# A change to a kernel

A Trainium2 kernel in raw Bass. Each change is traced through the code before it is run; then its result is given, and at the end why.

## The inputs

The reference program's inputs, by name, type and shape:

~~~text
x: float32 [6250, 160]
src: int32 [200000]
dst: int32 [200000]
edge_attr_10: float32 [200000, 10]
edge_attr_4: float32 [200000, 4]
edge_attr_64: float32 [200000, 64]
node_vec1: float32 [6250, 1]
node_vec1_n2: float32 [6250, 1]
node_vec1_n3: float32 [6250, 1]
L0_gnn_Ws_sc_a: float32 [64, 64]
L0_gnn_Wv_sc_a: float32 [32, 32]
L0_gnn_Ws_sc_c: float32 [64, 64]
L0_gnn_Wv_sc_c: float32 [32, 32]
L0_gnn_Ws_l1_a: float32 [64, 64]
L0_gnn_Wv_l1_a: float32 [32, 32]
L0_gnn_Ws_l1_c: float32 [64, 64]
L0_gnn_Wv_l1_c: float32 [32, 32]
L0_gnn_W_fc1: float32 [10, 100]
L0_gnn_W_fc2: float32 [100, 192]
L0_gnn_Ws_l2_a: float32 [96, 96]
L0_gnn_Wv_l2_a: float32 [96, 96]
L0_gnn_Ws_l2_c: float32 [96, 96]
L0_gnn_Wv_l2_c: float32 [96, 96]
L0_gnn_Ws_l3: float32 [96, 64]
L0_gnn_Wv_l3: float32 [96, 32]
L1_gnn_lin1_ws: float32 [64, 64]
L1_gnn_lin1_wv: float32 [32, 32]
L1_gnn_fc_w1: float32 [64, 64]
L1_gnn_fc_w2: float32 [64, 224]
L1_gnn_sc_ws: float32 [64, 96]
L1_gnn_sc_wv: float32 [32, 32]
L1_gnn_lin2_ws: float32 [96, 96]
L1_gnn_lin2_wv: float32 [128, 32]
~~~

## The kernel

This version passes the check below. Parts that the changes do not touch are left out, as marked.

~~~python
from contextlib import ExitStack
import numpy as np
import concourse.bass as bass
from concourse import mybir
F32 = mybir.dt.float32
I32 = mybir.dt.int32
ALU = mybir.AluOpType
ACT = mybir.ActivationFunctionType
P = 128
NODES, EDGES = 6250, 200000
S, V = 64, 32
V3 = 3 * V
D = V3 + S
NB0, H0 = 10, 100
NB1, H1 = 64, 64
MID = 96
S1 = 96
TPU, UPB = 5, 2
NBODY = 5
NT = TPU * UPB * NBODY
NPAD = NT * P
assert NPAD > NODES and (TPU * UPB) % 2 == 0
TPG = 4
GE = TPG * P
GPB = 4
BODIES = -(-EDGES // (GE * GPB))
G = BODIES * GPB
EPAD = G * GE
T = G * TPG
WIN = 40
assert WIN == 40 and all(((n >> 3) * 205) >> 10 == n // WIN for n in range(NPAD))
SUMW = NPAD + WIN
GQ = 4
GP = G // GQ
assert GP * GQ == G and GP <= P
TAB = 4
EXTRA_BITS = 8
assert NPAD // WIN - 1 < 1 << EXTRA_BITS
WPITCH = 256
WARM_UP = 5
HALF = NT // 2
GAP, ROW = 82, 164
MEAN, VAR = 80, 81
AHEAD = 2
GATHERED = 16 * TPG
C_S, C_X = float(np.sin(np.pi / 8)), float(np.cos(np.pi / 8))
INV_NN = 0.25
EPS = 1e-5
R3, R2 = 1 / float(np.sqrt(3)), 1 / float(np.sqrt(2))
class Layer:
    def __init__(self, index):
        self.index = index
        self.wn = 192 if index == 0 else 256
        self.used = 320 if index == 0 else 512
        self.act_scales = 3 if index == 0 else 4
        self.tiles_per_product = 1 if index == 0 else 2
        self.kin = NB0 if index == 0 else 2 * NB1
        self.hid = H0 if index == 0 else 2 * H1
        self.group_cols = GE // self.tiles_per_product
        self.silu_scale = 1.0 if index == 0 else 1 / float(np.sqrt(NB1))
def kept_tensors(nc, ctx):
    w = {}
    for name, shape, dt in (
        ("fc1_0", [P, H0], F32), ("fc2_0", [H0, 192], F32), ("fc1_1", [P, P], F32), ("fc2_1", [P, 256], F32),
        ("node_s0", [P, 384], F32), ("node_v0", [P, 384], F32), ("node_s1", [P, 160], F32), ("node_v1", [P, 192], F32),
        ("out0", [P, 256], F32), ("out1", [P, 384], F32), ("ident", [P, P], F32), ("iota", [P, WIN], F32),
        ("attr", [P, NT, 3], F32), ("masked", [P, NT, 2], F32), ("table", [1, G, TAB], I32),
        ("dst_rel", [P, T + AHEAD * TPG], F32), ("rs", [P, NT], F32), ("ars", [P, NT], F32),
    ):
        w[name] = ctx.enter_context(nc.sbuf_tensor("k_" + name, shape, dt))
    w["index"] = [ctx.enter_context(nc.sbuf_tensor(f"k_index{q}", [P, 2 * TPG], I32)) for q in range(2)]
    return w
def features(row):
    return row.rearrange("p (h n) -> p h n", n=GAP)[:, :, 0:MEAN]
def halves(row):
    return row.rearrange("p (h n) -> p h n", n=MEAN)
def at_least(engine, sem, value):
    if not (isinstance(value, int) and value <= 0):
        engine.wait_ge(sem, value)
def setup_phase(nc, d, w, sums):
    with ExitStack() as ctx:
        def sb(name, shape, dt=F32):
            return ctx.enter_context(nc.sbuf_tensor(name, shape, dt))
        def sem(name):
            return ctx.enter_context(nc.semaphore(name))
        CHUNKS = (0, 2, 6, 14, 22, 30, 40, NT)
        STORES = (0, 10, 20, 30, 40, 46, NT)
        BATCH, RING = 10, 2
        PIECES, BY_ACT = 8, 2
        BANKS, IDENTITIES = 5, 10
        x_v, x_s = sb("s_xv", [P, NPAD]), sb("s_xs", [P, NPAD // 2])
        l2, l3 = sb("s_l2", [MID, 4, P]), sb("s_l3", [MID, S + V])
        dst_by_group = sb("dst_by_group", [GP, GQ, GE], I32)
        lo_f, hi_f, span_f, extra_f, part_sum = (sb(n, [GP, GQ]) for n in ("lo_f", "hi_f", "span_f", "extra_f", "part_sum"))
        total = sb("total", [GP, 1])
        span_i, lo_i = sb("span_i", [GP, GQ], I32), sb("lo_i", [GP, GQ], I32)
        entries = sb("entries", [GP, GQ, TAB], I32)
        earlier = sb("earlier", [GP, GP])
        zero = sb("zero", [P, 1])
        minus = sb("minus", [P, 2, P])
        lo_all = sb("lo_all", [P, G], I32)
        dst_tile = sb("dst_tile_i", [P, T], I32)
        iota_i = sb("iota_i", [P, WIN], I32)
        part_a = [sb(f"part_a{b}", [P, D]) for b in range(4)]
        h0 = sb("h0", [P, RING * BATCH, D])
        ps_out = ctx.enter_context(nc.psum_tensor("ps_out", [P, 512], F32))
        ps_before = ctx.enter_context(nc.psum_tensor("ps_before", [P, 512], F32))
        ps_centre = ctx.enter_context(nc.psum_tensor("ps_centre", [P, 512], F32))
        ps_node = [ctx.enter_context(nc.psum_tensor(f"s_psn{b}", [P, 512], F32)) for b in range(BANKS)]
        node_in, attr_in, weights_in, l_in = (sem(n) for n in ("node_in", "attr_in", "weights_in", "l_in"))
        x_in = [sem(f"s_x_in{c}") for c in range(len(CHUNKS) - 1)]
        dst_in, dtile_in, index_in = sem("dst_in"), sem("dtile_in"), sem("s_index_in")
        padded = sem("padded")
        identity, iota_made, earlier_made, zero_made, minus_made = (
            sem(n) for n in ("identity", "iota_made", "earlier_made", "zero_made", "minus_made"))
        out0_done, out0_cleared, scaled = (sem(n) for n in ("out0_done", "out0_cleared", "scaled"))
        low, grp, totalled, counted = (sem(n) for n in ("low", "grp", "totalled", "counted"))
        lo_out, lo_in, tab_out, tab_in = (sem(n) for n in ("lo_out", "lo_in", "tab_out", "tab_in"))
        node_mm, part_ready, h_ready = (sem(n) for n in ("s_node_mm", "s_part_ready", "s_h_ready"))
        h_out = [sem(f"s_h_out{r}") for r in range(RING)]
        centre_mm, centred = sem("centre_mm"), sem("centred")
        rel_made, made = sem("rel_made"), sem("made")
        block = ctx.enter_context(nc.Block())
        SCALES = (
            ("node_s0", 256, 384, C_S), ("node_v0", 192, 384, C_S),
            ("fc2_0", 0, 160, INV_NN), ("fc2_0", 160, 192, INV_NN * R3),
            ("fc2_1", 0, 160, INV_NN / 8), ("fc2_1", 160, 192, INV_NN / 8 * R3), ("fc2_1", 192, 224, INV_NN / 8 * R2),
            ("fc2_1", 224, 256, -INV_NN / 8 * R2),
            ("out1", 0, 256, 0.5 / float(np.sqrt(128))), ("out1", 256, 384, 1 / float(np.sqrt(96))),
        )
        CENTRED_SCALES = (("node_s1", 0, 160, 1 / 8), ("node_v1", 0, V3, 1 / float(np.sqrt(V))),
                          ("node_v1", V3, 2 * V3, 0.5 / float(np.sqrt(V))))
        OTHERS = ("fc1_0", "fc2_0", "fc1_1", "fc2_1", "node_s1", "node_v1", "out1")
        def tile_of(k):
            return k // 2 + HALF * (k % 2)
        @block.sync
        def _(sp):
            def load(c):
                a, b = CHUNKS[c] * P, CHUNKS[c + 1] * P
                sp.dma_start(x_v[0:V3, a:b], d["xT_v"][:, a:b]).then_inc(x_in[c], 16)
                sp.dma_start(x_s[:, a // 2:b // 2], d["xT_s"][:, a // 2:b // 2]).then_inc(x_in[c], 16)
            def store(c):
                a, b = STORES[c], STORES[c + 1]
                sp.wait_ge(h_ready, b)
                at = a % (RING * BATCH)
                for odd in range(2):
                    first, last = tile_of(a + odd), tile_of(b - 2 + odd) + 1
                    sp.dma_start(d["table0"][first * P:last * P, :].rearrange("(k p) n -> p k n", p=P),
                                 h0[:, at + odd:at + b - a:2, :]).then_inc(h_out[a // BATCH % RING], 16)
            load(0)
            sp.dma_start(w["node_v0"][:, :], d["node_v0"]).then_inc(node_in, 16)
            for c in range(1, 4):
                load(c)
            sp.dma_start(dst_by_group[:, :, :], d["dst_by_group"]).then_inc(dst_in, 16)
            for c in range(4, len(CHUNKS) - 1):
                load(c)
            for name in OTHERS:
                sp.dma_start(w[name][:, :], d[name]).then_inc(weights_in, 16)
            sp.dma_start(dst_tile[:, :], d["dst_tile"]).then_inc(dtile_in, 16)
            sp.dma_start(l2[:, :, :], d["l2"]).then_inc(l_in, 16)
            sp.dma_start(l3[:, :], d["l3"]).then_inc(l_in, 16)
            for q in range(2):
                sp.dma_start(w["index"][q][:, :], d["src"][:, 2 * TPG * q:2 * TPG * (q + 1)]).then_inc(index_in, 16)
            for c in range(len(STORES) - 1):
                store(c)
                if STORES[c + 1] == 30:
                    sp.wait_ge(low, 2)
                    sp.dma_start(d["lo_dram"].rearrange("(p q) -> p q", q=GQ), lo_i[:, :]).then_inc(lo_out, 16)
                if STORES[c + 1] == 40:
                    sp.wait_ge(lo_out, 16)
                    sp.dma_start(lo_all[:, :], d["lo_dram"].rearrange("(a g) -> a g", a=1).broadcast_to([P, G])).then_inc(lo_in, 16)
                    sp.wait_ge(grp, 12)
                    sp.dma_start(d["tab_dram"].rearrange("(p q) c -> p q c", q=GQ), entries[:, :, :]).then_inc(tab_out, 16)
                if STORES[c + 1] == 46:
                    sp.wait_ge(tab_out, 16)
                    sp.dma_start(w["table"][:, :, :], d["tab_dram"].rearrange("(a g) c -> a g c", a=1)).then_inc(tab_in, 16)
            for r in range(RING):
                sp.wait_ge(h_out[r], 32 * sum(a // BATCH % RING == r for a in STORES[:-1]))
            sp.wait_ge(tab_in, 16)
            sp.wait_ge(index_in, 32)
        @block.gpsimd
        def _(pool):
            nc.gpsimd.memset(w["ident"][:, :], 0.0).then_inc(made, 1)
            nc.gpsimd.memset(zero[:, :], 0.0).then_inc(zero_made, 1)
            nc.gpsimd.memset(minus[:, :, :], 0.0).then_inc(made, 1)
            nc.gpsimd.memset(earlier[:, :], 1.0).then_inc(made, 1)
            pool.wait_ge(made, 3)
            nc.gpsimd.affine_select(out=w["ident"][:, :], in_=w["ident"][:, :], compare_op=ALU.not_equal, fill=1.0,
                                    base=0, pattern=[[-1, P]], channel_multiplier=1).then_inc(identity, 1)
            nc.gpsimd.affine_select(out=earlier[:, :], in_=earlier[:, :], compare_op=ALU.is_ge, fill=0.0,
                                    base=-1, pattern=[[1, GP]], channel_multiplier=-1).then_inc(earlier_made, 1)
            nc.gpsimd.memset(minus[:, 0, MEAN:MEAN + 1], -1.0).then_inc(minus_made, 1)
            nc.gpsimd.memset(minus[:, 1, MEAN - 34:MEAN - 33], -1.0).then_inc(minus_made, 1)
            nc.gpsimd.iota(iota_i[:, :], [[1, WIN]], base=0, channel_multiplier=0).then_inc(iota_made, 1)
            step = SUMW // PIECES
            for c in range(BY_ACT, PIECES):
                nc.gpsimd.memset(sums[:, :, c * step:(c + 1) * step], 0.0)
        @block.scalar
        def _(act):
            act.dma_start(w["node_s0"][:, :], d["node_s0"]).then_inc(node_in, 16)
            act.dma_start(w["attr"][:, :, :], d["attr"]).then_inc(attr_in, 16)
            act.wait_ge(zero_made, 1)
            step = SUMW // PIECES
            for c in range(BY_ACT):
                nc.scalar.activation(sums[:, :, c * step:(c + 1) * step],
                                     zero[:, :].unsqueeze(1).broadcast_to([P, 4, step]), ACT.Copy)
            act.wait_ge(attr_in, 16)
            def part(k):
                act.wait_ge(node_mm, k + 1)
                at_least(act, h_ready, k - 3)
                nc.scalar.activation(part_a[k % 4][:, :], ps_node[k % BANKS][:, 0:D], ACT.Copy,
                                     scale=w["attr"][:, tile_of(k), 0:1]).then_inc(part_ready, 1)
            def scale(name, c0, c1, factor):
                nc.scalar.activation(w[name][:, c0:c1], w[name][:, c0:c1], ACT.Copy, scale=factor).then_inc(scaled, 1)
            for k in range(NT):
                part(k)
                if k == 24:
                    act.wait_ge(weights_in, 16 * len(OTHERS))
                    act.wait_ge(node_in, 32)
                if k >= 24 and k % 2 == 0 and k // 2 - 12 < len(SCALES):
                    scale(*SCALES[k // 2 - 12])
            act.wait_ge(out0_cleared, 1)
            act.wait_ge(out0_done, 1)
            nc.scalar.activation(w["out0"][:, 0:P].rearrange("p (k n) -> p k n", k=2)[:, :, 0:V],
                                 ps_out[:, 0:2 * V].rearrange("p (k n) -> p k n", k=2), ACT.Copy, scale=C_X).then_inc(scaled, 1)
            nc.scalar.activation(w["out0"][:, P:2 * P], ps_out[:, 2 * V:192], ACT.Copy, scale=C_X).then_inc(scaled, 1)
            act.wait_ge(centred, 2)
            for entry in CENTRED_SCALES:
                scale(*entry)
            act.wait_ge(scaled, len(SCALES) + len(CENTRED_SCALES) + 2)
        @block.tensor
        def _(pe):
            pe.wait_ge(identity, 1)
            for c in range(IDENTITIES):
                nc.tensor.matmul(ps_out[:, 0:P], w["ident"][:, :], w["ident"][:, :], start=True, stop=True)
            pe.wait_ge(node_in, 32)
            def project(k):
                if k in CHUNKS:
                    pe.wait_ge(padded, CHUNKS.index(k) + 1)
                    pe.wait_ge(x_in[CHUNKS.index(k)], 32)
                at_least(pe, h_ready, k - BANKS + 1)
                out = ps_node[k % BANKS][:, 0:2 * D].rearrange("p (a n) -> p a n", a=2)
                nc.tensor.matmul(out[:, :, S:D], x_v[:, k * P:(k + 1) * P], w["node_v0"][:, 0:192], start=True, stop=True)
                nc.tensor.matmul(out[:, :, 0:S], x_s[:, k // 2 * P:(k // 2 + 1) * P], w["node_s0"][:, P * (k % 2):P * (k % 2) + P],
                                 start=True, stop=True).then_inc(node_mm, 1)
            def count_extras():
                pe.wait_ge(earlier_made, 1)
                pe.wait_ge(totalled, 1)
                nc.tensor.matmul(ps_before[0:GP, 0:1], earlier[:, :], total[:, :], start=True, stop=True).then_inc(counted, 1)
            def centre():
                pe.wait_ge(weights_in, 16 * len(OTHERS))
                pe.wait_ge(minus_made, 2)
                nc.tensor.matmul(ps_centre[:, 0:192], minus[:, 0, :], w["node_v1"][:, :], start=True, stop=True)
                nc.tensor.matmul(ps_centre[:, 192:352], minus[:, 1, :], w["node_s1"][:, :], start=True, stop=True).then_inc(centre_mm, 1)
            def fold_out0():
                pe.wait_ge(l_in, 32)
                for k in range(2):
                    nc.tensor.matmul(ps_out[:, V * k:V * k + V], l2[:, k, :], l3[:, S:S + V], start=True, stop=True)
                for k in range(2):
                    c0 = 2 * V + S * k
                    last = nc.tensor.matmul(ps_out[:, c0:c0 + S], l2[:, 2 + k, :], l3[:, 0:S], start=True, stop=True)
                last.then_inc(out0_done, 1)
            for k in range(NT):
                project(k)
                if k == 35:
                    count_extras()
                if k == 41:
                    centre()
                if k == 44:
                    fold_out0()
        @block.vector
        def _(dve):
            def add_c(k):
                dve.wait_ge(part_ready, k + 1)
                if k % BATCH == 0 and k >= RING * BATCH:
                    dve.wait_ge(h_out[k // BATCH % RING], 32 * (k // BATCH // RING))
                nc.vector.scalar_tensor_tensor(
                    out=h0[:, k % (RING * BATCH), :], in0=ps_node[k % BANKS][:, D:2 * D], scalar=w["attr"][:, tile_of(k), 1:2],
                    in1=part_a[k % 4][:, :], op0=ALU.mult, op1=ALU.add).then_inc(h_ready, 1)
            def small():
                nc.vector.memset(w["out0"][:, :], 0.0).then_inc(out0_cleared, 1)
                nc.vector.memset(w["dst_rel"][:, T:T + AHEAD * TPG], 0.0)
            def lowest():
                dve.wait_ge(dst_in, 16)
                nc.vector.tensor_reduce(lo_f[:, :], dst_by_group[:, :, :], mybir.AxisListType.X, ALU.min).then_inc(low, 1)
            def lowest_kept():
                dve.wait_ge(low, 1)
                nc.vector.tensor_scalar(lo_i[:, :], lo_f[:, :], float(NPAD - 1), None, ALU.min).then_inc(low, 1)
            def highest():
                nc.vector.tensor_reduce(hi_f[:, :], dst_by_group[:, :, :], mybir.AxisListType.X, ALU.max).then_inc(grp, 1)
            def spans():
                dve.wait_ge(grp, 1)
                nc.vector.scalar_tensor_tensor(out=span_f[:, :], in0=hi_f[:, :], scalar=float(NPAD - 1), in1=lo_f[:, :],
                                               op0=ALU.min, op1=ALU.subtract).then_inc(grp, 1)
                dve.wait_ge(grp, 2)
                nc.vector.tensor_scalar(span_i[:, :], span_f[:, :], 0.0, None, ALU.max).then_inc(grp, 1)
            def extras():
                dve.wait_ge(grp, 3)
                nc.vector.tensor_scalar(span_i[:, :], span_i[:, :], 3, None, ALU.arith_shift_right).then_inc(grp, 1)
                dve.wait_ge(grp, 4)
                nc.vector.tensor_scalar(span_i[:, :], span_i[:, :], 205, None, ALU.mult).then_inc(grp, 1)
                dve.wait_ge(grp, 5)
                nc.vector.tensor_scalar(entries[:, :, 1], span_i[:, :], 10, None, ALU.arith_shift_right).then_inc(grp, 1)
            def totals():
                dve.wait_ge(grp, 6)
                nc.vector.tensor_copy(extra_f[:, :], entries[:, :, 1]).then_inc(grp, 1)
                dve.wait_ge(low, 2)
                nc.vector.scalar_tensor_tensor(out=entries[:, :, 0], in0=lo_i[:, :], scalar=float(1 << EXTRA_BITS),
                                               in1=entries[:, :, 1], op0=ALU.mult, op1=ALU.add)
                dve.wait_ge(grp, 7)
                nc.vector.tensor_reduce(total[:, :], extra_f[:, :], mybir.AxisListType.X, ALU.add).then_inc(totalled, 1)
                nc.vector.memset(part_sum[:, 0:1], 0.0).then_inc(grp, 1)
                nc.vector.memset(entries[:, :, 3], 0)
            def partial(q):
                dve.wait_ge(grp, 8 + q)
                nc.vector.tensor_tensor(part_sum[:, q + 1:q + 2], part_sum[:, q:q + 1], extra_f[:, q:q + 1], ALU.add).then_inc(grp, 1)
            def table_entries():
                dve.wait_ge(grp, 11)
                dve.wait_ge(counted, 1)
                nc.vector.tensor_tensor(entries[:, :, 2], part_sum[:, :], ps_before[0:GP, 0:1].broadcast_to([GP, GQ]),
                                        ALU.add).then_inc(grp, 1)
            def add_centre():
                dve.wait_ge(centre_mm, 1)
                nc.vector.tensor_tensor(w["node_v1"][:, :], w["node_v1"][:, :], ps_centre[:, 0:192], ALU.add).then_inc(centred, 1)
                nc.vector.tensor_tensor(w["node_s1"][:, :], w["node_s1"][:, :], ps_centre[:, 192:352], ALU.add).then_inc(centred, 1)
            def relative():
                dve.wait_ge(lo_in, 16)
                dve.wait_ge(dtile_in, 16)
                nc.vector.scalar_tensor_tensor(
                    out=w["dst_rel"][:, 0:T].rearrange("p (g t) -> p g t", t=TPG),
                    in0=dst_tile[:, :].rearrange("p (g t) -> p g t", t=TPG), scalar=float(NPAD - 1),
                    in1=lo_all[:, :].unsqueeze(2).broadcast_to([P, G, TPG]), op0=ALU.min, op1=ALU.subtract).then_inc(rel_made, 1)
            for c in range(len(CHUNKS) - 1):
                nc.vector.memset(x_v[V3:P, CHUNKS[c] * P:CHUNKS[c + 1] * P], 0.0).then_inc(padded, 1)
            dve.wait_ge(attr_in, 16)
            for k in range(NT):
# ... lines 337 to 363 left out
def edge_phase(nc, d, w, sums, nodes, layer):
    L = layer.index
    table_dram = d[f"table{L}"]
    BASE_LOADS = 32 if L == 0 else 16
    with ExitStack() as ctx:
        def sb(name, shape, dt=F32):
            return ctx.enter_context(nc.sbuf_tensor(f"e{L}_{name}", shape, dt))
        def psum(name, shape):
            return ctx.enter_context(nc.psum_tensor(f"e{L}_{name}", shape, F32))
        def sem(name):
            return ctx.enter_context(nc.semaphore(f"e{L}_{name}"))
        index, dst_rel = w["index"], w["dst_rel"]
        attr = [sb(f"attr{q}", [P, 2 * TPG, 6]) for q in range(2)]
# ... lines 377 to 408 left out
        def _(sp):
            def load(i, q):
                tiles = bass.ds((2 * i + q) * (2 * TPG), 2 * TPG)
                if not isinstance(i, int):
                    for j in (2 * q, 2 * q + 1):
                        sp.wait_ge(gathered[j], GATHERED * i)
                    sp.dma_start(index[q][:, :], d["src"][:, tiles]).then_inc(index_in[q], 16)
                    sp.wait_ge(hid_done, GPB * i - GPB + 2 * q + 2)
                cols = 2 * layer.group_cols
                if L == 0 and isinstance(i, int):
                    sp.wait_ge(zeroed, 2)
                sp.dma_start(inputs[q][0:layer.kin, :], d[f"inputs{L}"][:, bass.ds((2 * i + q) * cols, cols)]).then_inc(inputs_in[q], 16)
                if not isinstance(i, int):
                    sp.wait_ge(sum_done, GPB * i - GPB + 2 * q + 2)
                sp.dma_start(attr[q][:, :, :], d["edge_attr"][:, tiles, :]).then_inc(attr_in[q], 16)
            def load_base(i):
                if not isinstance(i, int):
                    sp.wait_ge(sum_done, GPB * i - GPB + 2)
                rows_of = bass.ds(i * P, P)
                if L == 0:
                    sp.dma_start(nodes[:, bass.ds(i, 1), :], d["x"][rows_of, :].rearrange("(k p) n -> p k n", p=P)).then_inc(base_in, 16)
                    sp.dma_start(xb[:, :], d["xT"][rows_of, :]).then_inc(base_in, 16)
                else:
                    sp.dma_start(xb[:, :], d["yT"][rows_of, :]).then_inc(base_in, 16)
            def store_self(i):
                sp.wait_ge(self_ready, i + 1)
                sp.dma_start(d["self1"][bass.ds(i * P, P), :], self_t[:, :]).then_inc(self_out, 16)
            load(0, 0)
            load(0, 1)
            load_base(0)
            with sp.Fori(1, NT) as i:
                load(i, 0)
                load(i, 1)
                load_base(i)
                if L == 1:
                    store_self(i - 1)
            if L == 1:
                store_self(NT - 1)
            with sp.Fori(NT, BODIES) as i:
                load(i, 0)
                load(i, 1)
            if L == 1:
                sp.wait_ge(self_out, 16 * NT)
        @block.gpsimd
        def _(pool):
            def gather(count, j):
                q = j // 2
                if not isinstance(count, int):
                    pool.wait_ge(prepared, 1)
                    pool.wait_ge(index_in[q], count)
                    pool.wait_ge(msg_done[j], count)
                for t in range(TPG):
                    c = (j % 2) * TPG + t
                    pool.indirect_dma_start(
                        out=rows[j][:, t, :], out_offset=None, in_=table_dram,
                        in_offset=bass.IndirectOffsetOnAxis(ap=index[q][:, c:c + 1], axis=0),
                    ).then_inc(gathered[j], 16)
            for j in range(GPB):
                gather(0, j)
            with pool.Fori(16, 16 * BODIES, 16) as count:
                for j in range(GPB):
                    gather(count, j)
        @block.scalar
        def _(act):
            def scale_matches(i, j):
                g, q, e0 = GPB * i + j, j // 2, (j % 2) * TPG
                act.wait_ge(hid_done, g + 1)
                at_least(act, w_done, g - 1)
                nc.scalar.activation(hidden[j % 2][:, :], ps_h[0:layer.hid, 0:layer.group_cols], ACT.Silu,
                                     scale=layer.silu_scale).then_inc(silu_done, 1)
                if j % 2 == 0:
                    act.wait_ge(attr_in[q], 16 * i + 16)
                act.wait_ge(matched, g + 1)
                for t in range(TPG):
                    for c, e in enumerate((1, 2, 3, 0)[:layer.act_scales]):
                        last = nc.scalar.activation(match[j][:, t, c, :], match[j][:, t, 4, :], ACT.Copy,
                                                    scale=attr[q][:, e0 + t, e:e + 1])
                last.then_inc(scaled, 1)
            for j in range(GPB):
                scale_matches(0, j)
            with act.Fori(1, BODIES) as i:
                for j in range(GPB):
                    scale_matches(i, j)
        @block.tensor
        def _(pe):
            def hid(i, j):
                if j % 2 == 0:
                    pe.wait_ge(inputs_in[j // 2], 16 * i + 16)
                at_least(pe, silu_done, GPB * i + j)
                n = layer.group_cols
                nc.tensor.matmul(ps_h[0:layer.hid, 0:n], w[f"fc1_{L}"][:, :], inputs[j // 2][:, (j % 2) * n:(j % 2) * n + n],
                                 start=True, stop=True).then_inc(hid_done, 1)
# ... lines 501 to 514 left out
                def product(g, c0, f, which, n=1, first=False, end=False):
                    return nc.tensor.matmul(out[32 * g:32 * g + 32, c0:c0 + n, :], m[:, f:f + 32],
                                            m5[:, which:which + n, :], start=first and opens, stop=end and closes)
# ... lines 518 to 540 left out
            def base(i):
                pe.wait_ge(base_in, BASE_LOADS * i + BASE_LOADS)
                if L == 0:
                    both = ps_base[:, 0:2 * D].rearrange("p (a n) -> p a n", a=2)
                    nc.tensor.matmul(both[:, :, 0:V3], xb[:, 0:P], w["node_v0"][:, 192:384], start=True, stop=True)
                    return nc.tensor.matmul(both[:, :, V3:D], xb[:, P:2 * P], w["node_s0"][:, 256:384], start=True, stop=True)
                nc.tensor.matmul(ps_base[:, 0:V3], xb[:, 0:P], w["node_v1"][:, V3:2 * V3], start=True, stop=True)
                return nc.tensor.matmul(ps_base[:, V3:V3 + S1], xb[:, P:2 * P], w["node_s1"][:, S:S + S1], start=True, stop=True)
# ... lines 549 to 589 left out
        def _(dve):
# ... lines 591 to 599 left out
            def rel_of(g):
                return dst_rel[:, bass.ds(g * TPG, TPG)]
            def match_group(g, into):
                return nc.vector.tensor_tensor(into[:, :, 4, :], iota_t, rel_of(g).unsqueeze(2).broadcast_to([P, TPG, WIN]),
                                               ALU.is_equal)
            def window_of(g):
                both = dve.value_load(w["table"][0:1, bass.ds(g, 1), 0:1], min_val=0, max_val=(NPAD << EXTRA_BITS) - 1)
                return (nc.s_assert_within(both >> EXTRA_BITS, 0, NPAD - 1,
                                           skip_runtime_bounds_check_because="setup keeps destinations below NPAD"),
                        nc.s_assert_within(both & ((1 << EXTRA_BITS) - 1), 0, NPAD // WIN - 1,
                                           skip_runtime_bounds_check_because="a span is below NPAD"))
            def node_terms(i):
                row = nodes[:, bass.ds(i, 1), :].rearrange("p k n -> p (k n)")
                if L == 0:
                    nc.vector.scalar_tensor_tensor(out=features(row), in0=halves(ps_base[:, 0:D]), scalar=w["attr"][:, bass.ds(i, 1), 0],
                                                   in1=features(row), op0=ALU.mult, op1=ALU.add).then_inc(base_part, 1)
                    dve.wait_ge(base_part, i + 1)
                    nc.vector.scalar_tensor_tensor(out=features(row), in0=halves(ps_base[:, D:2 * D]), scalar=w["attr"][:, bass.ds(i, 1), 1],
                                                   in1=features(row), op0=ALU.mult, op1=ALU.add)
                    return
                at_least(dve, self_out, 16 * i)
                nc.vector.tensor_scalar(self_t[:, :], ps_base[:, 0:V3 + S1], w["ars"][:, bass.ds(i, 1)], None, ALU.mult).then_inc(self_ready, 1)
                nc.vector.tensor_scalar(features(row), features(row), nodes[:, bass.ds(i, 1), MEAN], w["rs"][:, bass.ds(i, 1)],
                                        ALU.subtract, ALU.mult)
            def add_group(i, o, window_at, earlier, count, with_base=False):
# ... lines 625 to 629 left out
                at = sums[:, :, bass.ds(start, WIN)]
                nc.vector.tensor_tensor(at, at, window, ALU.add).then_inc(added, 1)
                if with_base:
                    node_terms(i)
                with dve.If(extras):
                    before = dve.value_load(w["table"][0:1, bass.ds(g, 1), 2:3], min_val=0, max_val=G * (NPAD // WIN))
                    with dve.Fori(0, extras) as x:
                        dve.wait_ge(added, g + 1)
                        nc.vector.tensor_scalar(rel_of(g), rel_of(g), -float(WIN), None, ALU.add).then_inc(x_rel, 1)
                        there = nc.s_assert_within(
                            start + (x + 1) * WIN, 0, NPAD - 1,
# ... lines 641 to 643 left out
                        with dve.Fori(0, TPG) as t:
# ... lines 645 to 656 left out
                            dve.wait_ge(x_sum_done, done)
                            nc.vector.tensor_tensor(at, at, window, ALU.add).then_inc(x_added, 1)
                            dve.wait_ge(x_added, done)
                    with dve.Fori(0, extras) as x:
                        dve.wait_ge(x_rel, 2 * before + extras + x)
                        nc.vector.tensor_scalar(rel_of(g), rel_of(g), float(WIN), None, ALU.add).then_inc(x_rel, 1)
            def messages(i, j):
                g, q, e0 = GPB * i + j, j // 2, (j % 2) * TPG
                if j % 2 == 0:
# ... lines 666 to 668 left out
                    if L == 0:
                        nc.vector.tensor_copy(e_p, attr[q][:, :, :])
                    nc.vector.tensor_copy(e_kept[q][:, :, :], attr[q][:, :, :]).then_inc(e_copied, 1)
                match_group(g + AHEAD, match[(j + AHEAD) % GPB]).then_inc(matched, 1)
                if j % 2 == 0:
                    dve.wait_ge(e_copied, 2 * i + q + 1)
                r, m = rows[j], msg[j % 2]
                def comps(ap):
                    return ap.rearrange("p t (c n) -> p t c n", n=V)
# ... lines 678 to 684 left out
                def w_v(w0):
                    return wt[:, :, w0:w0 + V].unsqueeze(2).broadcast_to([P, TPG, 3, V])
# ... lines 687 to 713 left out
def layer0_nodes_phase(nc, d, w, sums, nodes):
    with ExitStack() as ctx:
        def sb(name, shape):
            return ctx.enter_context(nc.sbuf_tensor(f"m_{name}", shape, F32))
        def psum(name, shape):
            return ctx.enter_context(nc.psum_tensor(f"m_{name}", shape, F32))
        def sem(name):
            return ctx.enter_context(nc.semaphore(f"m_{name}"))
        TRANSPOSE, COPY, NEXT, SCALE = 5, 6, 10, 11
        RING_T, RING_H = 15, 10
        LAST = 45
# ... lines 725 to 733 left out
        h_out = [sem(f"h_out{u}") for u in range(RING_H // TPU)]
        agg_mm, y_part, y_done, statted, momented = (sem(n) for n in ("agg_mm", "y_part", "y_done", "statted", "momented"))
        eps_made, dev_done, rs_done, ars_done, tr_mm, tr_copied, next_mm, h_ready = (
            sem(n) for n in ("eps_made", "dev_done", "rs_done", "ars_done", "tr_mm", "tr_copied", "next_mm", "h_ready"))
        block = ctx.enter_context(nc.Block())
        @block.gpsimd
        def _(pool):
            for n in range(NT):
                pool.wait_ge(agg_mm, n + 1)
                nc.gpsimd.memset(sums[:, :, n * P:(n + 1) * P if n < NT - 1 else SUMW], 0.0)
        @block.sync
        def _(sp):
            for q in range(2):
                sp.dma_start(w["index"][q][:, :], d["src"][:, 2 * TPG * q:2 * TPG * (q + 1)]).then_inc(index_in, 16)
            def rows(name, a, b):
                return d[name][a * P:b * P, :].rearrange("(k p) n -> p k n", p=P)
            def store_yT(u):
                a, b = TPU * u, TPU * u + TPU
                sp.wait_ge(tr_copied, b)
                sp.dma_start(rows("yT", a, b), yT[:, a % RING_T:a % RING_T + TPU, :]).then_inc(yT_out[u % len(yT_out)], 16)
            def store_h(a, b):
                sp.wait_ge(h_ready, b)
                sp.dma_start(rows("table1", a, b), h1[:, a % RING_H:a % RING_H + b - a, :]).then_inc(h_out[a // TPU % len(h_out)], 16)
            for u in range(NT // TPU):
                store_yT(u)
                if TPU * u < LAST:
                    store_h(TPU * u, TPU * u + TPU)
            store_h(LAST, LAST + 3)
            store_h(LAST + 3, NT)
            for u in range(len(yT_out)):
                sp.wait_ge(yT_out[u], 16 * len(range(u, NT // TPU, len(yT_out))))
            for u in range(len(h_out)):
                sp.wait_ge(h_out[u], 16 * (len(range(u, NT // TPU, len(h_out))) + (u == LAST // TPU % len(h_out))))
            sp.wait_ge(index_in, 32)
        @block.scalar
        def _(act):
            def copy(n):
                act.wait_ge(tr_mm, n + 1)
                if n % TPU == 0 and n >= RING_T:
                    u = n // TPU
                    act.wait_ge(yT_out[u % len(yT_out)], 16 * (u // len(yT_out)))
                at_least(act, next_mm, n - RING_T + 1)
                nc.scalar.activation(yT[:, n % RING_T, :], ps_tr[n % 2][:, 0:2 * P], ACT.Copy).then_inc(tr_copied, 1)
            def scale(n):
                act.wait_ge(next_mm, n + 1)
                act.wait_ge(ars_done, n // TPU + 1)
                if n % TPU == 0 and n >= RING_H:
                    u = n // TPU
                    act.wait_ge(h_out[u % len(h_out)], 16 * (u // len(h_out)))
                nc.scalar.activation(h1[:, n % RING_H, :], ps_next[n % 3][:, 0:D], ACT.Copy,
                                     scale=w["ars"][:, n:n + 1]).then_inc(h_ready, 1)
            def deviations(u):
                of = slice(TPU * u, TPU * u + TPU)
                act.wait_ge(momented, TPU * u + TPU)
                nc.scalar.activation(dev[:, of], nodes[:, of, VAR], ACT.Sqrt, bias=eps[:, :]).then_inc(dev_done, 1)
            act.wait_ge(eps_made, 1)
            for turn in range(COPY, NT + SCALE):
                if turn < NT + COPY:
                    copy(turn - COPY)
                if turn >= 8 and (turn - 8) % TPU == 0 and turn < NT + 8:
                    deviations((turn - 8) // TPU)
                if turn >= SCALE:
                    scale(turn - SCALE)
        @block.tensor
        def _(pe):
            def aggregate(n):
                at_least(pe, y_done, n - 2)
                both = ps_agg[n % 3][:, 0:2 * D].rearrange("p (a n) -> p a n", a=2)
                nodes_of = slice(n * P, (n + 1) * P)
                nc.tensor.matmul(both[:, :, V3:D], sums[:, 3, nodes_of], w["out0"][:, P:2 * P], start=True, stop=False)
                nc.tensor.matmul(both[:, :, 0:2 * V], sums[:, 0, nodes_of], w["out0"][:, 0:P], start=False, stop=False)
                nc.tensor.matmul(both[:, :, 2 * V:V3], sums[:, 2, nodes_of],
                                 w["out0"][:, 0:P].rearrange("p (a n) -> p a n", a=2)[:, :, 0:V], start=False, stop=False)
                nc.tensor.matmul(both[:, :, V:V3], sums[:, 1, nodes_of], w["out0"][:, 0:P], start=False,
                                 stop=True).then_inc(agg_mm, 1)
            def transpose(n):
                pe.wait_ge(momented, n + 1)
                at_least(pe, tr_copied, n - 1)
                nc.tensor.transpose(ps_tr[n % 2][:, 0:P], nodes[:, n, 0:P], w["ident"][:, :])
                nc.tensor.transpose(ps_tr[n % 2][:, P:2 * P], nodes[:, n, ROW - 2 - P:ROW - 2], w["ident"][:, :]).then_inc(tr_mm, 1)
            def next_layer(n):
                pe.wait_ge(tr_copied, n + 1)
                at_least(pe, h_ready, n - 2)
                out = ps_next[n % 3]
                nc.tensor.matmul(out[:, S:D], yT[:, n % RING_T, 0:P], w["node_v1"][:, 0:V3], start=True, stop=True)
                nc.tensor.matmul(out[:, 0:S], yT[:, n % RING_T, P:2 * P], w["node_s1"][:, 0:S], start=True,
                                 stop=True).then_inc(next_mm, 1)
            for turn in range(NT + NEXT):
                if turn < NT:
                    aggregate(turn)
                if TRANSPOSE <= turn < NT + TRANSPOSE:
                    transpose(turn - TRANSPOSE)
                if turn >= NEXT:
                    next_layer(turn - NEXT)
        @block.vector
        def _(dve):
            def add_a(n):
                dve.wait_ge(agg_mm, n + 1)
                row = features(nodes[:, n, :])
                nc.vector.scalar_tensor_tensor(out=row, in0=halves(ps_agg[n % 3][:, 0:D]), scalar=w["masked"][:, n, 0:1],
                                               in1=row, op0=ALU.mult, op1=ALU.add).then_inc(y_part, 1)
            def add_c(n):
                dve.wait_ge(y_part, n + 1)
                row = features(nodes[:, n, :])
                nc.vector.scalar_tensor_tensor(out=row, in0=halves(ps_agg[n % 3][:, D:2 * D]), scalar=w["masked"][:, n, 1:2],
                                               in1=row, op0=ALU.mult, op1=ALU.add).then_inc(y_done, 1)
            def statistics(n):
                dve.wait_ge(y_done, n + 1)
                nc.vector.bn_stats(stats[n % 3][:, :], features(nodes[:, n, :])).then_inc(statted, 1)
            def moments(n):
                dve.wait_ge(statted, n + 1)
                nc.vector.bn_aggr(nodes[:, n, MEAN:VAR + 1], stats[n % 3][:, :]).then_inc(momented, 1)
            def reciprocals(u):
                dve.wait_ge(dev_done, u + 1)
                of = slice(TPU * u, TPU * u + TPU)
                nc.vector.reciprocal(w["rs"][:, of], dev[:, of]).then_inc(rs_done, 1)
            def factors(u):
                dve.wait_ge(rs_done, u + 1)
                of = slice(TPU * u, TPU * u + TPU)
                nc.vector.tensor_tensor(w["ars"][:, of], w["rs"][:, of], w["attr"][:, of, 0], ALU.mult).then_inc(ars_done, 1)
            nc.vector.memset(eps[:, :], EPS).then_inc(eps_made, 1)
            for turn in range(NT + 6):
                if turn < NT:
                    add_a(turn)
                if 1 <= turn < NT + 1:
                    add_c(turn - 1)
                if 2 <= turn < NT + 2:
                    statistics(turn - 2)
                if 3 <= turn < NT + 3:
                    moments(turn - 3)
                if turn >= 9 and (turn - 9) % TPU == 0:
                    reciprocals((turn - 9) // TPU)
                if turn >= 10 and (turn - 10) % TPU == 0:
                    factors((turn - 10) // TPU)
def layer1_nodes_phase(nc, d, w, sums, nodes):
    with ExitStack() as ctx:
        def sb(name, shape):
            return ctx.enter_context(nc.sbuf_tensor(f"f_{name}", shape, F32))
        def sem(name):
            return ctx.enter_context(nc.semaphore(f"f_{name}"))
        O1 = V3 + S1
        RING, BANKS = 6, 8
        BATCHES = (0, 10, 20, 30, 40, 46, NT)
        DEVIATIONS, RECIPROCALS, SHIFTS, NORMS = 5, 6, 7, 8
        CHUNKS = (0, 5, 15, 30, NT)
        STORES = (0, 5, 10, 15, 20, 25, 30, 35, 40, 45, 48, NT)
# ... lines 880 to 886 left out
        ps = [ctx.enter_context(nc.psum_tensor(f"f_ps{b}", [P, 512], F32)) for b in range(BANKS)]
# ... lines 888 to 893 left out
        def _(sp):
            def rows(name, a, b):
                return d[name][a * P:b * P, :].rearrange("(k p) n -> p k n", p=P)
            for c in range(len(CHUNKS) - 1):
                a, b = CHUNKS[c], CHUNKS[c + 1]
                sp.dma_start(self_rows[:, a:b, :], rows("self1", a, b)).then_inc(self_in[c], 16)
            for c in range(len(STORES) - 1):
                a, b = STORES[c], STORES[c + 1]
                sp.wait_ge(normed, b)
                sp.dma_start(rows("out", a, b), self_rows[:, a:b, 0:D]).then_inc(stored, 16)
            sp.wait_ge(stored, 16 * (len(STORES) - 1))
        @block.tensor
        def _(pe):
            for n in range(NT):
                at_least(pe, pre_ready, n - BANKS + 1)
                o, of = ps[n % BANKS], slice(n * P, (n + 1) * P)
                nc.tensor.matmul(o[:, 2 * V:2 * V + P], sums[:, 3, of], w["out1"][:, 2 * P:3 * P], start=True, stop=False)
                nc.tensor.matmul(o[:, 0:2 * V], sums[:, 0, of], w["out1"][:, 0:2 * V], start=False, stop=False)
                nc.tensor.matmul(o[:, 2 * V:2 * V + P], sums[:, 2, of], w["out1"][:, P:2 * P], start=False, stop=False)
                nc.tensor.matmul(o[:, V:V + P], sums[:, 1, of], w["out1"][:, 0:P], start=False, stop=True).then_inc(agg_mm, 1)
        @block.scalar
        def _(act):
            def gates(n):
                act.wait_ge(pre_ready, n + 1)
                at_least(act, y_done, n - RING + 1)
                nc.scalar.activation(post[n % RING][:, V3:D], pre[n % RING][:, V3:D], ACT.Silu)
                nc.scalar.activation(tanh[n % RING][:, :], pre[n % RING][:, D:O1], ACT.Tanh, scale=0.5).then_inc(acted, 1)
            def deviations(b):
                of = slice(BATCHES[b], BATCHES[b + 1])
                act.wait_ge(momented, BATCHES[b + 1])
                nc.scalar.activation(dev[:, of], moments_of[:, of, 1], ACT.Sqrt, bias=eps[:, :]).then_inc(dev_done, 1)
            def normalize(n, b):
                act.wait_ge(shift_done, b + 1)
                nc.scalar.activation(halves(self_rows[:, n, 0:D]), features(nodes[:, n, :]), ACT.Identity, bias=shift[:, n:n + 1],
                                     scale=rs[:, n:n + 1]).then_inc(normed, 1)
            act.wait_ge(eps_made, 1)
            normalized = 0
            for turn in range(NT + NORMS):
                if turn < NT:
                    gates(turn)
                if turn - DEVIATIONS in BATCHES[1:]:
                    deviations(BATCHES.index(turn - DEVIATIONS) - 1)
                for _ in range(2):
                    b = sum(end <= normalized for end in BATCHES[1:])
                    if normalized < NT and BATCHES[b + 1] + NORMS <= turn:
                        normalize(normalized, b)
                        normalized += 1
            for n in range(normalized, NT):
                normalize(n, sum(end <= n for end in BATCHES[1:]))
        @block.vector
        def _(dve):
            def before_gates(n):
                dve.wait_ge(agg_mm, n + 1)
                if n in CHUNKS:
                    dve.wait_ge(self_in[CHUNKS.index(n)], 16)
                at_least(dve, gated, n - RING + 1)
                nc.vector.scalar_tensor_tensor(out=pre[n % RING][:, :], in0=ps[n % BANKS][:, 0:O1], scalar=w["attr"][:, n, 0:1],
                                               in1=self_rows[:, n, :], op0=ALU.mult, op1=ALU.add).then_inc(pre_ready, 1)
            def gate(n):
                dve.wait_ge(acted, n + 1)
                nc.vector.scalar_tensor_tensor(
                    out=post[n % RING][:, 0:V3].rearrange("p (c n) -> p c n", n=V),
                    in0=tanh[n % RING][:, :].unsqueeze(1).broadcast_to([P, 3, V]), scalar=1.0,
                    in1=pre[n % RING][:, 0:V3].rearrange("p (c n) -> p c n", n=V), op0=ALU.add, op1=ALU.mult).then_inc(gated, 1)
            def residual(n):
                dve.wait_ge(gated, n + 1)
                row = features(nodes[:, n, :])
                nc.vector.tensor_tensor(row, row, halves(post[n % RING][:, :]), ALU.add).then_inc(y_done, 1)
            def statistics(n):
                dve.wait_ge(y_done, n + 1)
                nc.vector.bn_stats(stats[n % 3][:, :], features(nodes[:, n, :])).then_inc(statted, 1)
            def moments(n):
                dve.wait_ge(statted, n + 1)
                nc.vector.bn_aggr(moments_of[:, n, :], stats[n % 3][:, :]).then_inc(momented, 1)
            def reciprocals(b):
                of = slice(BATCHES[b], BATCHES[b + 1])
                dve.wait_ge(dev_done, b + 1)
                nc.vector.reciprocal(rs[:, of], dev[:, of]).then_inc(rs_done, 1)
            def shifts(b):
                of = slice(BATCHES[b], BATCHES[b + 1])
                dve.wait_ge(rs_done, b + 1)
                nc.vector.scalar_tensor_tensor(out=shift[:, of], in0=moments_of[:, of, 0], scalar=-1.0, in1=rs[:, of],
                                               op0=ALU.mult, op1=ALU.mult).then_inc(shift_done, 1)
            nc.vector.memset(eps[:, :], EPS).then_inc(eps_made, 1)
            for turn in range(NT + SHIFTS + 1):
                if turn < NT:
                    before_gates(turn)
                if 2 <= turn < NT + 2:
                    gate(turn - 2)
                if 3 <= turn < NT + 3:
                    residual(turn - 3)
                if 4 <= turn < NT + 4:
                    statistics(turn - 4)
                if 5 <= turn < NT + 5:
                    moments(turn - 5)
                if turn - RECIPROCALS in BATCHES[1:]:
                    reciprocals(BATCHES.index(turn - RECIPROCALS) - 1)
                if turn - SHIFTS in BATCHES[1:]:
                    shifts(BATCHES.index(turn - SHIFTS) - 1)
INPUTS = (
# ... lines 994 to 1001 left out
SCRATCH = (
# ... lines 1003 to 1005 left out
def build(nc):
    d = {name: nc.dram_tensor("in_" + name, shape, dt, kind="ExternalInput").ap() for name, shape, dt in INPUTS}
    d["out"] = nc.dram_tensor("out", (NPAD, D), F32, kind="ExternalOutput").ap()
    for name, shape, dt in SCRATCH:
        d[name] = nc.dram_tensor("scratch_" + name, shape, dt).ap()
    with ExitStack() as ctx:
        w = kept_tensors(nc, ctx)
        sums = ctx.enter_context(nc.sbuf_tensor("sums", [P, 4, SUMW], F32))
        setup_phase(nc, d, w, sums)
        nodes = ctx.enter_context(nc.sbuf_tensor("nodes", [P, NT, ROW], F32))
# ... lines 1016 to 1022 left out
    def padded(v, n, fill=0):
        out = np.full((n,) + v.shape[1:], fill, v.dtype)
        out[:v.shape[0]] = v
        return out
    def by_partition(v):
        return np.ascontiguousarray(np.swapaxes(v.reshape((-1, P) + v.shape[1:]), 0, 1))
    def diagonal(*blocks):
        out = np.zeros((V3, V3 * len(blocks)), f)
        for k, block in enumerate(blocks):
            for c in range(3):
                out[V * c:V * c + V, V3 * k + V * c:V3 * k + V * c + V] = block
        return out
# ... lines 1035 to 1038 left out
    def in_turn(v):
        return v.reshape(-1, 2, HALF, P).transpose(0, 2, 1, 3).reshape(-1, NPAD)
# ... lines 1041 to 1081 left out
    for k, attr in enumerate("ac"):
# ... lines 1083 to 1088 left out
def kernel(**inputs):
    import concourse.bacc as bacc
    from concourse.bass_utils import run_bass_kernel_spmd
    nc = bacc.Bacc("TRN2", target_bir_lowering=False, num_devices=1)
    build(nc)
    out = run_bass_kernel_spmd(nc, [lay_out(inputs)], core_ids=[0]).results[0]["out"][:NODES]
    vectors = out[:, :V3].reshape(NODES, 3, V).transpose(0, 2, 1).reshape(NODES, V3)
    return np.concatenate([out[:, V3:], vectors], 1)
~~~

## The check

Each version is built for the chip and then run in the instruction-level simulator with its race detector on. The run must end, and the outputs must be finite and agree with the reference within bounds. A version can fail by a data race, a semaphore race, a deadlock, NaN or inf, wrong values, a read of memory that it has not written, or a refusal by the build. The simulator fills memory that was never written with NaN and refuses most reads of bytes that still belong to an earlier tile. The race detector takes semaphore waits and drains, with what follows from them, as order. Queue order serves between TensorE's matmuls and transposes, except in the row-tile case below; on another engine it does not order a compute instruction's write after an earlier compute instruction's read, whatever the distance. It also counts as data races, when nothing orders them, two engines on one PSUM bank and 32-partition quadrant, reads included; two matmuls from different row tiles of one tiling mode into one bank and quadrant; and two Pool instructions in which different Q7 cores both read or both write the same 16 partitions, the cores being counted from each operand's start partition. A wait on an engine's compute instruction covers its earlier compute instructions. Most reads of SBUF or PSUM bytes last written under another tensor's name are refused, padding included.

## Change 1, to the kernel above

~~~diff
--- before.py
+++ after.py
@@ -85,8 +85,8 @@
             return ctx.enter_context(nc.semaphore(name))
         CHUNKS = (0, 2, 6, 14, 22, 30, 40, NT)
         STORES = (0, 10, 20, 30, 40, 46, NT)
-        BATCH, RING = 10, 2
-        PIECES, BY_ACT = 8, 2
+        PIECES, BY_ACT = 8, 1
+        RING = 40
         BANKS, IDENTITIES = 5, 10
         x_v, x_s = sb("s_xv", [P, NPAD]), sb("s_xs", [P, NPAD // 2])
         l2, l3 = sb("s_l2", [MID, 4, P]), sb("s_l3", [MID, S + V])
@@ -101,8 +101,7 @@
         lo_all = sb("lo_all", [P, G], I32)
         dst_tile = sb("dst_tile_i", [P, T], I32)
         iota_i = sb("iota_i", [P, WIN], I32)
-        part_a = [sb(f"part_a{b}", [P, D]) for b in range(4)]
-        h0 = sb("h0", [P, RING * BATCH, D])
+        h0 = sb("h0", [P, RING, D])
         ps_out = ctx.enter_context(nc.psum_tensor("ps_out", [P, 512], F32))
         ps_before = ctx.enter_context(nc.psum_tensor("ps_before", [P, 512], F32))
         ps_centre = ctx.enter_context(nc.psum_tensor("ps_centre", [P, 512], F32))
@@ -117,7 +116,7 @@
         low, grp, totalled, counted = (sem(n) for n in ("low", "grp", "totalled", "counted"))
         lo_out, lo_in, tab_out, tab_in = (sem(n) for n in ("lo_out", "lo_in", "tab_out", "tab_in"))
         node_mm, part_ready, h_ready = (sem(n) for n in ("s_node_mm", "s_part_ready", "s_h_ready"))
-        h_out = [sem(f"s_h_out{r}") for r in range(RING)]
+        first_out, h_out = sem("s_first_out"), sem("s_h_out")
         centre_mm, centred = sem("centre_mm"), sem("centred")
         rel_made, made = sem("rel_made"), sem("made")
         block = ctx.enter_context(nc.Block())
@@ -138,22 +137,19 @@
             def load(c):
                 a, b = CHUNKS[c] * P, CHUNKS[c + 1] * P
                 sp.dma_start(x_v[0:V3, a:b], d["xT_v"][:, a:b]).then_inc(x_in[c], 16)
-                sp.dma_start(x_s[:, a // 2:b // 2], d["xT_s"][:, a // 2:b // 2]).then_inc(x_in[c], 16)
             def store(c):
                 a, b = STORES[c], STORES[c + 1]
                 sp.wait_ge(h_ready, b)
-                at = a % (RING * BATCH)
+                at = a % RING
                 for odd in range(2):
                     first, last = tile_of(a + odd), tile_of(b - 2 + odd) + 1
                     sp.dma_start(d["table0"][first * P:last * P, :].rearrange("(k p) n -> p k n", p=P),
-                                 h0[:, at + odd:at + b - a:2, :]).then_inc(h_out[a // BATCH % RING], 16)
+                                 h0[:, at + odd:at + b - a:2, :]).then_inc(h_out if c else first_out, 16)
             load(0)
             sp.dma_start(w["node_v0"][:, :], d["node_v0"]).then_inc(node_in, 16)
-            for c in range(1, 4):
+            for c in range(1, len(CHUNKS) - 1):
                 load(c)
             sp.dma_start(dst_by_group[:, :, :], d["dst_by_group"]).then_inc(dst_in, 16)
-            for c in range(4, len(CHUNKS) - 1):
-                load(c)
             for name in OTHERS:
                 sp.dma_start(w[name][:, :], d[name]).then_inc(weights_in, 16)
             sp.dma_start(dst_tile[:, :], d["dst_tile"]).then_inc(dtile_in, 16)
@@ -174,8 +170,8 @@
                 if STORES[c + 1] == 46:
                     sp.wait_ge(tab_out, 16)
                     sp.dma_start(w["table"][:, :, :], d["tab_dram"].rearrange("(a g) c -> a g c", a=1)).then_inc(tab_in, 16)
-            for r in range(RING):
-                sp.wait_ge(h_out[r], 32 * sum(a // BATCH % RING == r for a in STORES[:-1]))
+            sp.wait_ge(first_out, 32)
+            sp.wait_ge(h_out, 32 * (len(STORES) - 2))
             sp.wait_ge(tab_in, 16)
             sp.wait_ge(index_in, 32)
         @block.gpsimd
@@ -197,8 +193,14 @@
                 nc.gpsimd.memset(sums[:, :, c * step:(c + 1) * step], 0.0)
         @block.scalar
         def _(act):
+            def load(c):
+                a, b = CHUNKS[c] * P // 2, CHUNKS[c + 1] * P // 2
+                act.dma_start(x_s[:, a:b], d["xT_s"][:, a:b]).then_inc(x_in[c], 16)
             act.dma_start(w["node_s0"][:, :], d["node_s0"]).then_inc(node_in, 16)
+            load(0)
             act.dma_start(w["attr"][:, :, :], d["attr"]).then_inc(attr_in, 16)
+            for c in range(1, len(CHUNKS) - 1):
+                load(c)
             act.wait_ge(zero_made, 1)
             step = SUMW // PIECES
             for c in range(BY_ACT):
@@ -207,8 +209,9 @@
             act.wait_ge(attr_in, 16)
             def part(k):
                 act.wait_ge(node_mm, k + 1)
-                at_least(act, h_ready, k - 3)
-                nc.scalar.activation(part_a[k % 4][:, :], ps_node[k % BANKS][:, 0:D], ACT.Copy,
+                if k == RING:
+                    act.wait_ge(first_out, 32)
+                nc.scalar.activation(h0[:, k % RING, :], ps_node[k % BANKS][:, 0:D], ACT.Copy,
                                      scale=w["attr"][:, tile_of(k), 0:1]).then_inc(part_ready, 1)
             def scale(name, c0, c1, factor):
                 nc.scalar.activation(w[name][:, c0:c1], w[name][:, c0:c1], ACT.Copy, scale=factor).then_inc(scaled, 1)
@@ -272,11 +275,9 @@
         def _(dve):
             def add_c(k):
                 dve.wait_ge(part_ready, k + 1)
-                if k % BATCH == 0 and k >= RING * BATCH:
-                    dve.wait_ge(h_out[k // BATCH % RING], 32 * (k // BATCH // RING))
                 nc.vector.scalar_tensor_tensor(
-                    out=h0[:, k % (RING * BATCH), :], in0=ps_node[k % BANKS][:, D:2 * D], scalar=w["attr"][:, tile_of(k), 1:2],
-                    in1=part_a[k % 4][:, :], op0=ALU.mult, op1=ALU.add).then_inc(h_ready, 1)
+                    out=h0[:, k % RING, :], in0=ps_node[k % BANKS][:, D:2 * D], scalar=w["attr"][:, tile_of(k), 1:2],
+                    in1=h0[:, k % RING, :], op0=ALU.mult, op1=ALU.add).then_inc(h_ready, 1)
             def small():
                 nc.vector.memset(w["out0"][:, :], 0.0).then_inc(out0_cleared, 1)
                 nc.vector.memset(w["dst_rel"][:, T:T + AHEAD * TPG], 0.0)
~~~

### Trace

1. The hunks, in order.
 - Constants: `BATCH` goes, `RING` becomes 40 slots, `BY_ACT` goes from 2 to 1.
 - Buffers: the four `part_a` go; `h0` becomes `[P, 40, D]`.
 - Semaphores: the two `h_out` become `first_out` and one `h_out`.
 - SP: the `x_s` loads leave its `load`; `store` uses `at = a % RING` and the new semaphores; `dst_by_group` is issued after all loads; the final waits change.
 - ACT: its own `load(c)` writes `x_s` and increments `x_in[c]`; `part` writes `h0[:, k % RING, :]`, loses its `h_ready` wait, and gains a `first_out` wait at k = 40.
 - DVE: `add_c` loses its `h_out` waits and works in place on `h0`.

2. Space. D = 160, so `h0` goes from 20·640 = 12800 B to 25600 B, and `part_a` returns 2560 B: net +10240 B per partition. Does it fit?
 - Here BODIES = 98, G = 392, T = 1568, GP = 98.
 - Kept: 400+768+512+1024+1536+1536+640+768+1024+1536+512+160+600+400+6272+6304+200+200+64 = 24456.
 - `sums`: 4·6440·4 = 103040. Running total 127496.
 - Setup: 25600 (`x_v`) + 12800 (`x_s`) + 2048 + 384 + 8192 + 80 (five small) + 4 + 32 + 64 + 392 + 4 + 1024 + 1568 + 6272 + 160 + 25600 (`h0`) = 84224.
 - Sum: 211720 B. The Trainium skill's SBUF page gives about 208 KiB usable, roughly 212,800 B, so about 1,100 B remain. Rounding each tensor up to 32 B adds 88 in the kept set and 192 in setup, giving 212000, with about 800 B left.

 `nodes` is allocated only after `setup_phase` returns and its `ExitStack` has closed. The sum fits, narrowly. The exact reserve and any small builder constants are not printed, so a small risk stays.

3. The `x_s` load. SP increments `x_in[c]` by 16 for `x_v`, ACT by 16 for `x_s`. PE waits `pe.wait_ge(x_in[CHUNKS.index(k)], 32)`. Can 32 be reached with one transfer missing? Each `x_in[c]` gets exactly two increments of 16, so 32 is the full count of both, whichever queue issued them.
 - Columns: c = 0 gives 0:128, read by k = 0, 1 at `k // 2 * P` = 0.
 - c = 1 gives 128:384, read by k = 2..5.
 - c = 3 (14..22) gives 896:1408, read by k = 14..21.
 - The last, 40..50, gives 2560:3200, read by k = 40..49.

 The boundaries are all even, so no tile pair is split. ACT issues all these before `act.wait_ge(zero_made, 1)`, and none of them waits. The columns equal the old `a // 2:b // 2`.

4. SP order. `dst_by_group` now follows `load(6)`. Could a DVE wait on `dst_in` block SP? Every DMA before it is issued without any SP wait, the first wait being `sp.wait_ge(h_ready, b)` in `store(0)`. `dst_in` therefore reaches 16 on its own. `weights_in` and `l_in` are issued before that wait too.

5. Zeroing `sums`. `step` = 805 and 8·805 = 6440 = SUMW. ACT covers 0:805 (c = 0) and Pool covers c = 1..7, 805:6440. They are disjoint and leave no hole. ACT reads `zero` after `zero_made`.

6. `h0` producer and consumer. ACT writes slot k % 40 and increments `part_ready`; DVE waits `part_ready >= k + 1`, then reads and writes the same slot.
 - k = 0: ACT writes slot 0, DVE waits 1.
 - k = 23: slot 23, wait 24.
 - k = 39: slot 39, wait 40.

 The in-place operand is exact overlap, element for element, in one instruction. The Trainium skill's Vector page warns of partial overlap in 2-port modes; here the overlap is total, and `in0` lies in PSUM. There is one SBUF tensor input, so the two-quadrant hang condition does not arise either.

7. Slot reuse. Tiles 40..49 take slots 0..9. Earlier accesses there are ACT's write, DVE's read and write, and the DMA reads of `store(0)`. At k = 40 ACT executes `act.wait_ge(first_out, 32)`.
 - `store(0)` waits `h_ready >= 10` and issues two DMAs, slots 0:10:2 and 1:10:2, each adding 16 to `first_out`.
 - Nothing else increments it, since `h_out if c else first_out` picks it only for c = 0. The Trainium skill's DMA page says the full increment means all data has landed, so 32 covers both reads.
 - Through `h_ready >= 10` it also covers the DVE accesses to slots 0..9.

 Tiles 41..49 follow the same ACT wait. DVE's write of tile 40 follows `part_ready` 41, which follows that wait, so the removed DVE wait has a replacement.

8. Does some store read slots 0..9 again before they are rewritten? `store(4)` has a = 40, b = 46, at = 0: slots 0, 2, 4 and 1, 3, 5, after `h_ready >= 46`. `store(5)` has at = 6: slots 6, 8 and 7, 9, after 50. `store(3)` has at = 30 and slots 30..39, never reused. In DRAM, a = 46 gives tiles 23..24 and 48..49, two per DMA, matching two slots each. `store(0)` gives tiles 0..4 and 25..29, five each.

9. The removed `at_least(act, h_ready, k - 3)`. It protected the four `part_a`; did it also guard PSUM? For tile 5, bank 0: PE waits `h_ready >= 1`, so `add_c(0)` has ended. That followed `part_ready >= 1`, so ACT's read of bank 0 has ended as well. PE writes, then `node_mm` 6 releases ACT. For k = 49, bank 4, PE waits `h_ready >= 45`, which covers tile 44. ACT and DVE never share a bank: DVE takes bank k % 5 after ACT's instruction k, and ACT reaches that bank again only after PE's tile k + 5. The removed wait left nothing open.

10. Semaphore waits and block end. `h_out` gets c = 1..5, 5·32 = 160, and the wait is `32 * (len(STORES) - 2)` = 160, the total. No intermediate value of this shared semaphore is waited on, so overlapping DMAs cannot satisfy it early. `first_out` 32 is also a total.

11. Deadlock. ACT at k = 40 needs `store(0)`, which needs `h_ready` 10, from tiles 0..9, already past ACT. SP reaches `store(0)` first among its waits. No cycle forms. Lines 337 to 363, with DVE's placement of `relative` and the others, are left out and unchanged. SP's `lo_in` load still comes after `h_ready` 40, and the new ACT wait depends on none of it.

12. Stale names. No printed line still uses `BATCH` or `part_a` in `setup_phase`; the later `BATCHES` is a different name.

13. Weighing. No ordering or index fault was found. The riskiest new access is ACT's write of slot 0 for tile 40 while `store(0)` may be reading it, closed by `act.wait_ge(first_out, 32)`. The remaining doubt is the SBUF total of about 212000 B against about 212,800 B. A pass is the forecast, with a build refusal for space as the main alternative.

Verdict before the run: it passes the check (chance of passing: 90 in 100).

### Result

The version passed the check. It also gave the right result on a Trainium2 chip.

## Why change 1 passed

A near version failed with a semaphore race:

~~~text
SemaphoreRace: Activation (I-229) waits for semaphore $134 s_h_out >= 32, which can be met by SP (I-74) (incremented it to 16), SP (I-75) (incremented it to 32) and also by SP (I-80) (incremented it to 80), SP (I-81) (incremented it to 96): on hardware the wait may pass after either.
~~~

From that version to this one:

~~~diff
--- before.py
+++ after.py
@@ -117,5 +117,5 @@
         lo_out, lo_in, tab_out, tab_in = (sem(n) for n in ("lo_out", "lo_in", "tab_out", "tab_in"))
         node_mm, part_ready, h_ready = (sem(n) for n in ("s_node_mm", "s_part_ready", "s_h_ready"))
-        h_out = sem("s_h_out")
+        first_out, h_out = sem("s_first_out"), sem("s_h_out")
         centre_mm, centred = sem("centre_mm"), sem("centred")
         rel_made, made = sem("rel_made"), sem("made")
@@ -145,5 +145,5 @@
                     first, last = tile_of(a + odd), tile_of(b - 2 + odd) + 1
                     sp.dma_start(d["table0"][first * P:last * P, :].rearrange("(k p) n -> p k n", p=P),
-                                 h0[:, at + odd:at + b - a:2, :]).then_inc(h_out, 16)
+                                 h0[:, at + odd:at + b - a:2, :]).then_inc(h_out if c else first_out, 16)
             load(0)
             sp.dma_start(w["node_v0"][:, :], d["node_v0"]).then_inc(node_in, 16)
@@ -171,5 +171,6 @@
                     sp.wait_ge(tab_out, 16)
                     sp.dma_start(w["table"][:, :, :], d["tab_dram"].rearrange("(a g) c -> a g c", a=1)).then_inc(tab_in, 16)
-            sp.wait_ge(h_out, 32 * (len(STORES) - 1))
+            sp.wait_ge(first_out, 32)
+            sp.wait_ge(h_out, 32 * (len(STORES) - 2))
             sp.wait_ge(tab_in, 16)
             sp.wait_ge(index_in, 32)
@@ -210,5 +211,5 @@
                 act.wait_ge(node_mm, k + 1)
                 if k == RING:
-                    act.wait_ge(h_out, 32)
+                    act.wait_ge(first_out, 32)
                 nc.scalar.activation(h0[:, k % RING, :], ps_node[k % BANKS][:, 0:D], ACT.Copy,
                                      scale=w["attr"][:, tile_of(k), 0:1]).then_inc(part_ready, 1)
~~~

The riskiest place is ACT's write of tile 40 into `h0[:, k % RING, :]`. With `RING` at 40 it lands in slot 0, which the first store may still be reading. `act.wait_ge(first_out, 32)` at `k == RING` keeps it right. Only the two DMAs of `store(0)` increment `first_out`, 16 each, so 32 is the full count. Both were issued after `h_ready` 10, so the same wait also covers DVE's in-place work on slots 0 to 9. It orders ACT's writes of tiles 41 to 49 as well.

The near version put every store on one `h_out` and waited for 32. Its message says that SP I-74 and I-75 could meet that wait, and so could I-80 and I-81, which bring the count to 80 and 96. By that count the latter pair is likely `store(2)`, which needs only `h_ready` 30 and is ordered neither after ACT's wait nor after the increments of `store(0)`. The DMA page gives the hardware reason: each of up to 16 DMA engines adds its own share, so increments of a later DMA can fill the count while an earlier one is unfinished.

Here the later stores use `h_out`, which is waited on only at its total, `32 * (len(STORES) - 2)` = 160. No partial sum of it releases anything. The race rule comes from the message, the hardware reason from the skill page.

The trace in hindsight. Step 7 decided it: it names the reuse of slots 0 to 9 and shows that nothing but `store(0)` increments `first_out`. Step 10 adds that `h_out` is waited on only at its total of 160. Recounted, the SBUF sum is 127496 + 84224 = 211720 B, or 212000 B with rounding to 32 B, against about 212,800 B. The result settles the doubt over space: the build accepted the kernel. It also bears out step 11 for this build: the run ended despite the left-out lines 337 to 363, on which the placement of DVE's other work rests.

To carry over. When a ring wait is moved to another engine or several stores come to share a semaphore, check that every wait below the total counts only the DMAs that it must cover, with no later DMA able to add to that semaphore before the wait has passed, unless it is ordered after the increments that the wait counts.
